# A change to a kernel

A Trainium2 kernel in raw Bass. Each change is traced through the code before it is run; then its result is given, and at the end why.

## The inputs

From the reference program:

~~~python
kernel_name = 'mk_gnn_preln_d2_gnn_r8_67fe4c'
~~~

The reference program's inputs, by name, type and shape:

~~~text
x: float32 [1024, 512]
src: int32 [33792]
dst: int32 [33792]
L0_gnn_Wq: float32 [512, 512]
L0_gnn_bq: float32 [512]
L0_gnn_Wk: float32 [512, 512]
L0_gnn_bk: float32 [512]
L0_gnn_Wv: float32 [512, 512]
L0_gnn_bv: float32 [512]
L1_gnn_alpha: float32 []
L1_gnn_W: float32 [512, 512]
L1_gnn_b: float32 [512]
~~~

## The kernel

This version passes the check below. Parts that the changes do not touch are left out, as marked.

~~~python
import concourse.bass as bass
from concourse import mybir
from contextlib import ExitStack
F32 = mybir.dt.float32
F32R = mybir.dt.float32r
BF16 = mybir.dt.bfloat16
I32 = mybir.dt.int32
I8 = mybir.dt.int8
ALU = mybir.AluOpType
ACT = mybir.ActivationFunctionType
AX = mybir.AxisListType
P = 128
N, D, E = 1024, 512, 33792
NT = N // P
KD = D // P
ET = E // P
HALF = N // 2
NEG = -1.0e6
EPS = 1e-5
SCALE = 1.0 / float(D) ** 0.5
WIN = 24
GRP = 64
NG = N // GRP
TPB = 33
WSTEP, WBACK = 4, 10
EXACT = 4096
BATCH = 4
NB = ET // BATCH
RING = 4
def window(t):
    return min(max(P * (t // TPB) + WSTEP * (t % TPB) - WBACK, 0), N - WIN)
def pieces(t):
    w = window(t)
    return [(g, max(w, GRP * g), min(w + WIN, GRP * g + GRP)) for g in range(w // GRP, (w + WIN - 1) // GRP + 1)]
FIRST = {g: min(t for t in range(ET) if any(p[0] == g for p in pieces(t))) for g in range(NG)}
LAST = {g: max(t for t in range(ET) if any(p[0] == g for p in pieces(t))) for g in range(NG)}
PLAN = [(("Ma", 0), 3, None, 0), (("Ma", 1), 0, None, 2),
        (("M", 0), 1, None, 2), (("M", 1), 1, 0, 1), (("M", 2), 1, 1, 1), (("M", 3), 0, 2, 1),
        (("g", 0), 1, 3, 3), (("G", 0), 1, 4, 2), (("u", 0), 1, 5, 2), (("G", 1), 1, 6, 2), (("G", 2), 0, 7, 2),
        (("G", 3), 0, None, 3), (("G", 4), 0, None, 3), (("G", 5), 0, None, 3), (("G", 6), 0, None, 3),
        (("G", 7), 0, None, 2),
        (("V", 0), 0, None, 4), (("V", 1), 0, None, 4), (("V", 2), 0, None, 5), (("V", 3), 0, None, 4),
        (("V", 4), 0, None, 5), (("V", 5), 0, None, 4), (("V", 6), 0, None, NB), (("V", 7), 0, None, 0)]
LATE = 3
WARM = 36
START = 1
def schedule():
    groups, at, rounds, tiles, degrees, dots = [[("splitw", 0)]], 0, 0, 0, 0, 0
    for step, norms, tile, batches in PLAN:
        group = []
        for _ in range(norms):
            group += [(what, rounds - lag) for lag, what in enumerate(("sum", "squares", "rows")) if 0 <= rounds - lag < NT]
            rounds += 1
        if step == ("M", 1):
            group.append(("gsum", 0))
        if step == ("u", 0):
            group.append(("usum", 0))
        if step in (("G", 2), ("G", 3)):
            group.append(("wv", step[1] - 2))
        if step[0] == "G" and step[1]:
            group += [("c", n) for n in (range(dots, NT) if step[1] == 2 * KD - 1 else (dots,))]
            dots = group[-1][1] + 1
        group.append(step)
        if tile is not None:
            group.append(("T", tile))
            tiles += 1
        if at < min(at + batches, NB):
            group.append(("count", at, min(at + batches, NB)))
            at = group[-1][2]
        if degrees < 2 and tiles == NT and at > LAST[NG // 2 * (degrees + 1) - 1] // BATCH + LATE:
            group.append(("deg", degrees))
            degrees += 1
        groups.append(group)
    assert at == NB and rounds == NT + 2 and dots == NT
    groups.append([("deg", q) for q in range(degrees, 2)])
    return groups
GROUPS = schedule()
STEPS = [s for group in GROUPS for s in group]
VSTEPS = [s for group in GROUPS[:1] for s in group]
VSTEPS += [s for group in GROUPS[1:] for s in sorted(group, key=lambda s: s[0] != "count")]
def kept(a, b):
    return [g for g in range(NG) if a <= LAST[g] // BATCH < b]
PROJ = [s for s in STEPS if s[0] in ("M", "u", "g", "G", "V")]
NPROJ = len(PROJ)
def hi_before(n):
    return sum(s[0] in ("M", "u", "G", "V") for s in PROJ[:n])
def gnn_kernel(nc, x_d, src_d, dst_d, wqT_d, wkT_d, wv_d, wT_d, bq_d, bk_d, bv_d, b_d, alpha_d, out_d):
    with ExitStack() as ctx:
        base = ctx.enter_context(nc.sbuf_tensor("arena", [P, 53150], F32))
        top = nc.sbuf_base
        start = top - 53150 * 4
        at = [start + (-start) % 32]
        def region(nbytes):
            a = at[0]
            at[0] += (nbytes + 31) // 32 * 32
            assert at[0] <= top, (at[0], top)
            return a
        def place(name, shape, dt, offset):
            return nc.alloc_sbuf_tensor_at(name, shape, dt, offset=offset)
        def small(name, shape, dt):
            size = 2 if dt == BF16 else 4
            for s in shape[1:]:
                size *= s
            return place(name, shape, dt, region(size))
        KB = 1024
        r_hT, r_G, r_V, r_A = (region(32 * KB) for _ in range(4))
        r_x, r_W0, r_W2, r_W1, r_R = region(16 * KB), region(16 * KB), region(16 * KB), region(16 * KB), region(8 * KB)
        hT = [place("hT_hi", [P, KD, N], F32R, r_hT), place("hT_lo", [P, KD, N], F32R, r_hT + 16 * KB)]
        agT = [place("agT_hi", [P, KD, N], F32R, r_hT), place("agT_lo", [P, KD, N], F32R, r_hT + 16 * KB)]
        GT = [place("GT_hi", [P, NT, KD, P], F32R, r_G), place("GT_lo", [P, NT, KD, P], F32R, r_G + 16 * KB)]
        h2 = [place("h2_hi", [P, NT, D], F32R, r_G), place("h2_lo", [P, NT, D], F32R, r_G + 16 * KB)]
        wq_raw = place("wq_raw", [P, KD, D], F32, r_G + 24 * KB)
        wk_raw = place("wk_raw", [P, KD, D], F32, r_G + 8 * KB)
        g_terms, u_terms = place("g_terms", [P, KD, D], F32, r_G + 16 * KB), wq_raw
        t_g = g_terms[:, 0, :]
        V = [place("V_hi", [P, NT, D], F32R, r_V), place("V_lo", [P, NT, D], F32R, r_V + 16 * KB)]
        h1 = place("h1", [P, NT, D], F32, r_V)
        wk = [place("wk_hi", [P, KD, D], F32R, r_V + 16 * KB), place("wk_lo", [P, KD, D], F32R, r_V + 24 * KB)]
        o_sb = place("o_sb", [P, NT, D], F32, r_V)
        A = place("A", [P, NT, N], F32R, r_A)
        A_f = A[:, :, :].bitcast(F32)
        A_i = A[:, :, :].bitcast(I32)
        R = place("R", [P, NT, N], I8, r_R)
        bv_sb, u_sb, uh, t_u = (place(n, [P, D], F32, r_R + 2 * KB * i) for i, n in enumerate(("bv_sb", "u_sb", "uh", "t_u")))
        xs = place("xs", [P, NT, D], F32, r_x)
        wq = [place("wq_hi", [P, KD, D], F32R, r_W0), place("wq_lo", [P, KD, D], F32R, r_W0 + 8 * KB)]
        wv = [place("wv_hi", [P, KD, D], F32R, r_W0), place("wv_lo", [P, KD, D], F32R, r_W0 + 8 * KB)]
        wv_raw = place("wv_raw", [P, KD, D], F32, r_W0 + 8 * KB)
        KEY = 1280
# ... lines 130 to 134 left out
        M = [place("M_hi", [P, KD, D], F32R, r_W2), place("M_lo", [P, KD, D], F32R, r_W2 + 8 * KB)]
# ... lines 136 to 165 left out
        bn = small("bn", [P, NT, 6], F32)
        mv = small("mv", [P, NT, 2], F32)
        xsum, xsq, nmean = (small(n, [P, NT], F32) for n in ("xsum", "xsq", "nmean"))
        nhalf = small("nhalf", [P, 1], F32)
        var_e, rstd, nmr = (small(n, [P, 2, NT], F32) for n in ("var_e", "rstd", "nmr"))
# ... lines 171 to 175 left out
        bank = [ctx.enter_context(nc.psum_tensor(f"bank{i}", [P, 512], F32)) for i in range(8)]
        def sem(name):
            return ctx.enter_context(nc.semaphore(name))
        ld_edges, ld_wv, ld_wt = (sem(n) for n in ("ld_edges", "ld_wv", "ld_wt"))
        ld_wq, ld_wk = ([sem(f"{n}{q}") for q in range(2)] for n in ("ld_wq", "ld_wk"))
        ld_x = [sem(f"ld_x{i}") for i in range(4)]
# ... lines 182 to 188 left out
        w_lo = sem("w_lo")
# ... lines 190 to 192 left out
        summed, centred, squared, stats = sem("summed"), sem("centred"), sem("squared"), sem("stats")
        normed, relu = sem("normed"), sem("relu")
        hT_ps, hT_hi, hT_lo = sem("hT_ps"), sem("hT_hi"), sem("hT_lo")
        proj, proj_hi, proj_lo = sem("proj"), sem("proj_hi"), sem("proj_lo")
# ... lines 197 to 210 left out
        def part(T, hl, *ix):
            return T[hl].__getitem__(ix)
        def f(ap):
            return ap.bitcast(F32)
        def bcast(ap, dim, n):
            return ap.unsqueeze(dim).broadcast_to([*ap.shape[:dim], n, *ap.shape[dim:]])
        def proj_index(step):
            return PROJ.index(step)
        block = ctx.enter_context(nc.Block())
        @block.sync
        def _(sp):
            for q in range(2):
                for raw, w_d, loaded in ((wq_raw, wqT_d, ld_wq), (wk_raw, wkT_d, ld_wk)):
                    sp.dma_start(raw[:, 2 * q:2 * q + 2, :],
                                 w_d[2 * q * P:(2 * q + 2) * P, :].rearrange("(k p) n -> p k n", p=P)).then_inc(loaded[q], 16)
# ... lines 226 to 228 left out
            for i in range(4):
                sp.dma_start(xs[:, 2 * i:2 * i + 2, :],
                             x_d[2 * i * P:(2 * i + 2) * P, :].rearrange("(t p) n -> p t n", p=P)).then_inc(ld_x[i], 16)
            sp.dma_start(bv_sb[:, :], bv_d.partition_broadcast(P)).then_inc(ld_bv, 16)
            sp.wait_ge(proj, KD)
            sp.dma_start(wv_raw[:, :, :], wv_d.rearrange("(k p) n -> p k n", p=P)).then_inc(ld_wv, 16)
            sp.wait_ge(proj, NPROJ)
            sp.dma_start(b_sb[:, :], b_d.partition_broadcast(P)).then_inc(ld_b, 16)
            sp.wait_ge(counts_final, 1)
            sp.wait_ge(res_ready, NT)
            sp.dma_start(wt_raw[:, :, :], wT_d.rearrange("(k p) n -> p k n", p=P)).then_inc(ld_wt, 16)
            for n, (j, cols) in enumerate(OUT):
                sp.wait_ge(out_ready, n + 1)
                sp.dma_start(out_d[j * P:(j + 1) * P, cols], o_sb[:, j, cols]).then_inc(stored, 16)
            sp.wait_ge(stored, 16 * len(OUT))
        @block.gpsimd
        def _(pool):
            chain = [0]
            def link(ins):
                chain[0] += 1
                ins.then_inc(pool_chain, 1)
                pool.wait_ge(pool_chain, chain[0])
            def weight_lo(n, hl, raw, q, done):
                ks = slice(2 * q, 2 * q + 2)
                pool.wait_ge(w_hi, n)
                nc.gpsimd.tensor_tensor(hl[1][:, ks, :], raw[:, ks, :], f(hl[0][:, ks, :]), ALU.subtract).then_inc(done, 1)
            nc.gpsimd.memset(f(ones_r[:, :]), 1.0).then_inc(consts, 1)
            nc.gpsimd.iota(iota_i[:, 0:NT * WIN], [[1, NT * WIN]], base=0, channel_multiplier=0).then_inc(consts, 1)
            nc.gpsimd.iota(win_i[:, :], [[P, ET // TPB], [WSTEP, TPB]], base=-WBACK, channel_multiplier=0).then_inc(consts, 1)
            link(nc.gpsimd.memset(ident[:, :], 0.0))
            nc.gpsimd.affine_select(out=ident[:, :], in_=ident[:, :], compare_op=ALU.not_equal, fill=1.0, base=0,
                                    pattern=[[-1, P]], channel_multiplier=1).then_inc(consts, 1)
            nc.gpsimd.memset(nhalf[:, :], -0.5).then_inc(consts, 1)
            link(nc.gpsimd.iota(iotaG[:, :, :].bitcast(I32), [[N, NT], [1, GRP]], base=0, channel_multiplier=0))
            nc.gpsimd.tensor_copy(iotaG[:, :, :], iotaG[:, :, :].bitcast(I32)).then_inc(consts, 1)
            weight_lo(4, wk, wk_raw, 1, wk_lo)
            def tile_sum(out, terms, n, done):
                pool.wait_ge(term, KD * n)
                link(nc.gpsimd.tensor_tensor(terms[:, 0:2, :], terms[:, 0:2, :], terms[:, 2:4, :], ALU.add))
                nc.gpsimd.tensor_tensor(out, terms[:, 0, :], terms[:, 1, :], ALU.add).then_inc(done, 1)
            def minus_mean(t):
                pool.wait_ge(summed, t + 1)
                nc.gpsimd.tensor_scalar(nmean[:, t:t + 1], xsum[:, t:t + 1], -1.0 / D, None, ALU.mult).then_inc(centred, 1)
            def inverse_deviation(layer, t):
                link(nc.gpsimd.tensor_tensor(rstd[:, layer, t:t + 1], var_e[:, layer, t:t + 1], nhalf[:, :], ALU.pow))
            def norm0(t):
                pool.wait_ge(squared, t + 1)
                link(nc.gpsimd.tensor_scalar(var_e[:, 0, t:t + 1], xsq[:, t:t + 1], 1.0 / D, EPS, ALU.mult, ALU.add))
                inverse_deviation(0, t)
                nc.gpsimd.tensor_tensor(nmr[:, 0, t:t + 1], nmean[:, t:t + 1], rstd[:, 0, t:t + 1], ALU.mult).then_inc(normed, 1)
            def norm1(t):
                pool.wait_ge(stats, t + 1)
                link(nc.gpsimd.tensor_scalar(var_e[:, 1, t:t + 1], mv[:, t, 1:2], EPS, None, ALU.add))
                inverse_deviation(1, t)
                nc.gpsimd.tensor_scalar(nmr[:, 1, t:t + 1], mv[:, t, 0:1], rstd[:, 1, t:t + 1], -1.0,
                                        ALU.mult, ALU.mult).then_inc(normed, 1)
            def add_bv(t):
                pool.wait_ge(relu, t + 1)
                nc.gpsimd.tensor_tensor(xs[:, t, :], xs[:, t, :], bv_sb[:, :], ALU.add).then_inc(res_ready, 1)
            pool.wait_ge(consts, 5)
            for step, n, *to in STEPS:
                if step == "sum":
                    minus_mean(n)
                elif step == "squares":
                    norm0(n)
                elif step == "wv":
                    weight_lo(5 + n, wv, wv_raw, n, wv_lo)
                elif step == "gsum":
                    tile_sum(t_g, g_terms, 1, g_sum)
                elif step == "usum":
                    tile_sum(t_u[:, :], u_terms, 2, u_sum)
                elif step == "V":
                    if n == 0:
                        pool.wait_ge(ld_bv, 16)
                    add_bv(n)
                elif step == "count":
                    for g in kept(n, to[0]):
                        pool.wait_ge(count_kept, g + 1)
                        if g == NG // 2:
                            pool.wait_ge(deg_ps, 1)
                        cols = slice(g * GRP, (g + 1) * GRP)
                        link(nc.gpsimd.tensor_tensor(dfold[:, :, :], A_f[:, 0:4, cols], A_f[:, 4:8, cols], ALU.add))
                        link(nc.gpsimd.tensor_tensor(dfold[:, 0:2, :], dfold[:, 0:2, :], dfold[:, 2:4, :], ALU.add))
                        part = slice(g % (NG // 2) * GRP, (g % (NG // 2) + 1) * GRP)
                        nc.gpsimd.tensor_tensor(dpart[:, part], dfold[:, 0, :], dfold[:, 1, :], ALU.add).then_inc(deg_part, 1)
                        pool.wait_ge(deg_part, g + 1)
            pool.wait_ge(ld_b, 32)
            link(nc.gpsimd.tensor_scalar(b_sb[:, :], b_sb[:, :], alpha[:, :], None, ALU.mult))
            def fill(i):
                if i >= 2:
                    pool.wait_ge(pT_ps, 2 * (i - 1))
                else:
                    link(nc.gpsimd.memset(pr[i][:, :], 0.0))
                nc.gpsimd.tensor_scalar(pr[i % 2][:, :], pr[i % 2][:, :], 0.0, negc[:, i:i + 1],
                                        ALU.mult, ALU.add).then_inc(filled, 1)
            pool.wait_ge(c_ready, 1)
            pool.wait_ge(proj, NPROJ)
            fill(0)
            fill(1)
            for i in range(1, NT + 2):
                if i + 1 < NT:
                    fill(i + 1)
                if i >= 2:
                    norm1(i - 2)
                    pool.wait_ge(relu, NT + i - 1)
                    link(nc.gpsimd.tensor_tensor(xs[:, i - 2, :], xs[:, i - 2, :], b_sb[:, :], ALU.add))
                    nc.gpsimd.tensor_tensor(xs[:, i - 2, :], xs[:, i - 2, :], h2f[i % 2][:, :],
                                            ALU.add).then_inc(res2_ready, 1)
        @block.scalar
        def _(act):
            act.dma_start(bqk[:, 0, :], bq_d).then_inc(ld_bqk, 16)
            act.dma_start(bqk[:, 1, :], bk_d).then_inc(ld_bqk, 16)
            act.dma_start(alpha[:, :], alpha_d.partition_broadcast(P)).then_inc(ld_b, 16)
            groups = [0]
            his = [0]
            def norm_relu(layer, t, out):
                act.wait_ge(normed, layer * NT + t + 1)
                nc.scalar.activation(out, xs[:, t, :], ACT.Relu, bias=nmr[:, layer, t:t + 1],
                                     scale=rstd[:, layer, t:t + 1]).then_inc(relu, 1)
            for step, n, *to in STEPS:
                if step == "splitw":
                    for q in range(2):
                        ks = slice(2 * q, 2 * q + 2)
                        act.wait_ge(ld_wq[q], 16)
                        nc.scalar.activation(wq[0][:, ks, :], wq_raw[:, ks, :], ACT.Copy, scale=SCALE).then_inc(w_hi, 1)
                        act.wait_ge(ld_wk[q], 16)
                        nc.scalar.activation(wk[0][:, ks, :], wk_raw[:, ks, :], ACT.Copy).then_inc(w_hi, 1)
                        if q == 0:
                            act.wait_ge(consts, 2)
                            nc.scalar.activation(iotaL[:, :, :], bcast(iota_i[:, 0:P], 2, BATCH), ACT.Copy).then_inc(tables, 1)
                            nc.scalar.activation(iotaW[:, :, :], bcast(iota_i[:, 0:NT * WIN], 2, BATCH), ACT.Copy,
                                                 bias=1.0).then_inc(tables, 1)
                    act.wait_ge(vec_ready, 1)
                    for k in range(KD):
                        nc.scalar.activation(g_terms[:, k, :], wk_raw[:, k, :], ACT.Copy,
                                             scale=bqk_s[:, 0, k:k + 1]).then_inc(term, 1)
                elif step == "usum":
                    act.wait_ge(w_lo, 3)
                    for k in range(KD):
                        nc.scalar.activation(u_terms[:, k, :], wq_raw[:, k, :], ACT.Copy,
                                             scale=bqk_s[:, 1, k:k + 1]).then_inc(term, 1)
                elif step == "sum":
                    if n % 2 == 0:
                        act.wait_ge(ld_x[n // 2], 16)
                    nc.scalar.activation(h1[:, n, :], xs[:, n, :], ACT.Copy, accum_out=xsum[:, n:n + 1]).then_inc(summed, 1)
                elif step == "squares":
                    act.wait_ge(centred, n + 1)
                    nc.scalar.activation(h1[:, n, :], xs[:, n, :], ACT.Square, bias=nmean[:, n:n + 1],
                                         accum_out=xsq[:, n:n + 1]).then_inc(squared, 1)
                elif step == "wv":
                    act.wait_ge(ld_wv, 16)
                    ks = slice(2 * n, 2 * n + 2)
                    nc.scalar.activation(wv[0][:, ks, :], wv_raw[:, ks, :], ACT.Copy).then_inc(w_hi, 1)
                elif step == "rows":
                    norm_relu(0, n, h1[:, n, :])
                elif step == "T":
                    act.wait_ge(hT_ps, n + 1)
                    nc.scalar.activation(hT[0][:, :, n * P:(n + 1) * P],
                                         bank[6 + n % 2][:, :].rearrange("p (k c) -> p k c", k=KD),
                                         ACT.Copy).then_inc(hT_hi, 1)
                elif step == "count":
                    for g in kept(n, to[0]):
                        act.wait_ge(oh_used, LAST[g] // BATCH + 1)
                        nc.scalar.activation(A[:, :, g * GRP:(g + 1) * GRP],
                                             bank[g % 2][:, :].rearrange("p (h d) -> p h d", h=NT),
                                             ACT.Copy).then_inc(count_kept, 1)
                elif step == "deg":
                    act.wait_ge(deg_ps, n + 1)
                    nc.scalar.activation(bank[6 + n][0:1, :], bank[6 + n][0:1, :], ACT.Copy,
                                         accum_out=dsum[0:1, n:n + 1]).then_inc(deg_sum, 1)
                elif step in ("M", "u", "G", "V"):
                    i = proj_index((step, n))
                    ps = bank[2 + i % 4]
                    act.wait_ge(proj, i + 1)
                    if step == "M":
                        nc.scalar.activation(M[0][:, n, :], ps[:, :], ACT.Copy).then_inc(proj_hi, 1)
                    elif step == "u":
                        nc.scalar.activation(u_sb[:, :], ps[:, :], ACT.Copy).then_inc(proj_hi, 1)
                    elif step == "G":
                        half, m = n // KD, n % KD
                        if n == 0:
                            act.wait_ge(proj_lo, proj_index(("g", 0)) + 1)
                        nc.scalar.activation(GT[0][:, 4 * half:4 * half + 4, m, :],
                                             ps[:, :].rearrange("p (t c) -> p t c", t=4),
                                             ACT.Identity, bias=g0[:, m:m + 1]).then_inc(proj_hi, 1)
                    else:
                        if n == 0:
                            act.wait_ge(c_ready, 1)
                        nc.scalar.activation(V[0][:, n, :], ps[:, :], ACT.Copy).then_inc(proj_hi, 1)
            for i in range(NT + 2):
                if 1 <= i <= NT:
                    j = i - 1
                    if j >= 2:
                        act.wait_ge(attended, j - 1)
                    for q in range(2):
                        act.wait_ge(pT_ps, 2 * j + q + 1)
                        nc.scalar.activation(pT[j % 2][0][:, 4 * q:4 * q + 4, :],
                                             bank[q][:, :].rearrange("p (b c) -> p b c", b=4),
                                             ACT.Copy).then_inc(pT_hi, 1)
                if i < NT:
                    act.wait_ge(maxed, i + 1)
                    nc.scalar.activation(pr[i % 2][:, :], pr[i % 2][:, :], ACT.Exp, bias=negmax[:, i:i + 1],
                                         accum_out=rowsum[:, i:i + 1]).then_inc(expd, 1)
                if i == 3:
                    act.wait_ge(ld_wt, 16)
                    nc.scalar.activation(wt[0][:, :, :], wt_raw[:, :, :], ACT.Copy).then_inc(w_hi, 1)
                if i >= 2:
                    j = i - 2
                    if j >= 2:
                        act.wait_ge(h2_lo, j - 1)
                        act.wait_ge(res2_ready, j - 1)
                    norm_relu(1, j, h2f[j % 2][:, :])
                    act.wait_ge(relu, NT + j + 1)
                    nc.scalar.activation(h2[0][:, j, :], h2f[j % 2][:, :], ACT.Copy).then_inc(h2_hi, 1)
            for n in range(2 * KD):
                half, m = n // KD, n % KD
                act.wait_ge(agg_ps, n + 1)
                nc.scalar.activation(agT[0][:, m, half * HALF:(half + 1) * HALF], bank[AGG_BANK[n]][:, :],
                                     ACT.Copy).then_inc(agg_hi, 1)
        @block.vector
        def _(dve):
            chain = [0]
            def link(ins):
                chain[0] += 1
                ins.then_inc(dve_chain, 1)
                dve.wait_ge(dve_chain, chain[0])
            def edge_keys():
                dve.wait_ge(ld_edges, 32)
                nc.vector.tensor_scalar(key_i[0][:, :], src_i[:, :], P - 1, None, ALU.bitwise_and)
                nc.vector.tensor_scalar(key_i[1][:, :], src_i[:, :], N - P, None, ALU.bitwise_and)
                dve.wait_ge(consts, 3)
                link(nc.vector.tensor_scalar(win0[:, :], win_i[:, :], 0.0, float(N - WIN), ALU.max, ALU.min))
                link(nc.vector.tensor_tensor(key_t[0][:, :], dst_i[:, :], win0[:, :], ALU.subtract))
                nc.vector.tensor_copy(lo_b[:, :], key_i[0][:, :])
                nc.vector.scalar_tensor_tensor(out=key_t[1][:, :], in0=key_i[1][:, :], scalar=float(WIN) / P,
                                               in1=key_t[0][:, :], op0=ALU.mult, op1=ALU.add)
                link(nc.vector.tensor_scalar(key_t[2][:, :], key_t[0][:, :], float(WIN), None, ALU.is_lt))
                link(nc.vector.scalar_tensor_tensor(out=key_t[3][:, :], in0=key_t[0][:, :], scalar=0.0,
                                                    in1=key_t[2][:, :], op0=ALU.is_ge, op1=ALU.mult))
                link(nc.vector.scalar_tensor_tensor(out=key_b[:, :], in0=key_t[1][:, :], scalar=1.0,
                                                    in1=key_t[3][:, :], op0=ALU.add, op1=ALU.mult))
                dve.wait_ge(tables, 2)
            def one_hots(a, b):
                for q in range(a, b):
                    if q >= RING:
                        dve.wait_ge(oh_used, q - RING + 1)
                    tiles = slice(BATCH * q, BATCH * q + BATCH)
                    nc.vector.tensor_tensor(ohL[:, q % RING, :, :], iotaL[:, :, :], bcast(lo_b[:, tiles], 1, P), ALU.is_equal)
                    nc.vector.tensor_tensor(ohW[:, q % RING, :, :, :].rearrange("p h d b -> p (h d) b"), iotaW[:, :, :],
                                            bcast(key_b[:, tiles], 1, NT * WIN), ALU.is_equal).then_inc(oh_ready, 1)
            def row_stats(t):
                link(nc.vector.bn_stats(bn[:, t, :], xs[:, t, :]))
                nc.vector.bn_aggr(mv[:, t, :], bn[:, t, :]).then_inc(stats, 1)
            def split_lo(n, hl, raw, ks=slice(0, KD), scale=1.0):
                dve.wait_ge(w_hi, n)
                nc.vector.scalar_tensor_tensor(out=hl[1][:, ks, :], in0=raw[:, ks, :], scalar=scale, in1=f(hl[0][:, ks, :]),
                                               op0=ALU.mult, op1=ALU.subtract).then_inc(w_lo, 1)
            for step, n, *to in VSTEPS:
                if step == "splitw":
                    split_lo(1, wq, wq_raw, slice(0, 2), SCALE)
                    split_lo(2, wk, wk_raw, slice(0, 2))
                    edge_keys()
                    dve.wait_ge(ld_bqk, 32)
                    link(nc.vector.tensor_scalar(bqk_s[:, :, :], bqk[:, :, :], SCALE, None, ALU.mult))
                    nc.vector.tensor_tensor(bprod[:, :], bqk_s[:, 0, :], bqk[:, 1, :], ALU.mult).then_inc(vec_ready, 1)
                    one_hots(0, START)
                    split_lo(3, wq, wq_raw, slice(2, 4), SCALE)
                elif step == "count":
                    one_hots(max(n, START), to[0])
                elif step in ("sum", "squares", "rows", "Ma", "gsum", "usum", "wv"):
                    pass
                elif step == "deg":
                    dve.wait_ge(deg_sum, n + 1)
                    nc.vector.tensor_reduce(dmax[0:1, n:n + 1], bank[6 + n][0:1, :], AX.X, ALU.max).then_inc(deg_max, 1)
                elif step == "T":
                    dve.wait_ge(hT_hi, n + 1)
                    hi = hT[0][:, :, n * P:(n + 1) * P]
                    nc.vector.tensor_tensor(hT[1][:, :, n * P:(n + 1) * P],
                                            bank[6 + n % 2][:, :].rearrange("p (k c) -> p k c", k=KD), f(hi),
                                            ALU.subtract).then_inc(hT_lo, 1)
                elif step == "g":
                    i = proj_index((step, n))
                    dve.wait_ge(proj, i + 1)
                    nc.vector.tensor_copy(g0[:, :], bank[2 + i % 4][:, 0:KD]).then_inc(proj_lo, 1)
                elif step == "u":
                    i = proj_index((step, n))
                    dve.wait_ge(proj_hi, hi_before(i + 1))
                    nc.vector.memset(dbad[:, :], 0.0).then_inc(proj_lo, 1)
                elif step == "c":
                    dve.wait_ge(relu, n + 1)
                    dve.wait_ge(proj_hi, hi_before(proj_index(("u", 0)) + 1))
                    link(nc.vector.tensor_tensor_reduce(out=uh[:, :], in0=h1[:, n, :], in1=u_sb[:, :], scale=1.0,
                                                        scalar=0.0, op0=ALU.mult, op1=ALU.add, accum_out=c_f[:, n:n + 1]))
                    if n == NT - 1:
                        dve.wait_ge(bb_kept, 1)
                        link(nc.vector.tensor_scalar(negc[:, :], c_f[:, :], bb[:, :], None, ALU.add))
                        nc.vector.tensor_scalar(negc[:, :], negc[:, :], -1.0, NEG, ALU.mult, ALU.add).then_inc(c_ready, 1)
                else:
                    i = proj_index((step, n))
                    ps = bank[2 + i % 4]
                    dve.wait_ge(proj_hi, hi_before(i + 1))
                    if (step, n) == ("M", 0):
                        dve.wait_ge(bb_ps, 1)
                        nc.vector.tensor_reduce(bb[:, :], bank[7][:, 0:KD], AX.X, ALU.add).then_inc(bb_kept, 1)
                    if step == "M":
                        ins = nc.vector.tensor_tensor(M[1][:, n, :], ps[:, :], f(M[0][:, n, :]), ALU.subtract)
                    elif step == "G":
                        half, m = n // KD, n % KD
                        ins = nc.vector.scalar_tensor_tensor(
                            out=GT[1][:, 4 * half:4 * half + 4, m, :], in0=ps[:, :].rearrange("p (t c) -> p t c", t=4),
                            scalar=g0[:, m:m + 1], in1=f(GT[0][:, 4 * half:4 * half + 4, m, :]),
                            op0=ALU.add, op1=ALU.subtract)
                    else:
                        ins = nc.vector.tensor_tensor(V[1][:, n, :], ps[:, :], f(V[0][:, n, :]), ALU.subtract)
                    ins.then_inc(proj_lo, 1)
            dve.wait_ge(deg_max, 2)
            nc.vector.tensor_scalar(dbad[0:1, 0:1], dsum[0:1, 0:1], dsum[0:1, 1:2], float(E), ALU.add, ALU.not_equal)
            link(nc.vector.tensor_scalar(dbad[0:1, 1:2], dmax[0:1, 0:1], dmax[0:1, 1:2], float(EXACT), ALU.max, ALU.is_ge))
            nc.vector.tensor_tensor(flag[0:1, :], dbad[0:1, 0:1], dbad[0:1, 1:2], ALU.add).then_inc(flag_ready, 1)
            dve.wait_ge(flag_ready, 1)
            general = nc.vector.value_load(flag[0:1, 0:1], min_val=0, max_val=2)
            with dve.If(general > 0):
                dve.wait_ge(res_ready, NT)
                nc.vector.tensor_scalar(gen_key[:, :].bitcast(I32), src_i[:, :], P - 1, None, ALU.bitwise_and).then_inc(gen_prep, 1)
                dve.wait_ge(gen_prep, 1)
                nc.vector.tensor_copy(gen_lo[:, :], gen_key[:, :].bitcast(I32)).then_inc(gen_prep, 1)
                dve.wait_ge(gen_prep, 2)
                nc.vector.memset(gen0[:, :], 0.0)
                nc.vector.tensor_scalar(gen_i[:, :], src_i[:, :], N - P, None, ALU.bitwise_and).then_inc(gen_prep, 1)
                dve.wait_ge(gen_prep, 3)
                nc.vector.scalar_tensor_tensor(out=gen_key[:, :], in0=gen_i[:, :], scalar=float(N) / P, in1=dst_i[:, :],
                                               op0=ALU.mult, op1=ALU.add).then_inc(gen_prep, 1)
                nc.vector.memset(dbad[:, :], 0.0).then_inc(gen_R_s, 1)
                dve.wait_ge(gen_prep, 4)
                dve.wait_ge(consts, 6)
                with dve.Fori(0, NG) as g:
                    with dve.Fori(0, (ET // 2)) as q:
# ... lines 566 to 571 left out
                        last.then_inc(gen_ready, 1)
                    nc.vector.tensor_scalar(iotaG[:, :, :], iotaG[:, :, :], float(GRP), None, ALU.add).then_inc(gen_iota, 1)
                    dve.wait_ge(gen_ps, g + 1)
                    got = bank[0][:, :].rearrange("p (h d) -> p h d", h=NT)
# ... lines 576 to 587 left out
            def degree_columns():
                for j in range(NT):
                    ins = nc.vector.tensor_tensor_reduce(
                        out=diag_d[:, :], in0=bank[6 + j // 4][:, j % 4 * P:(j % 4 + 1) * P], in1=ident[:, :], scale=1.0,
                        scalar=0.0, op0=ALU.mult, op1=ALU.add, accum_out=deg[:, j:j + 1])
                    if j < NT - 1:
                        link(ins)
                ins.then_inc(deg_kept, 1)
                dve.wait_ge(deg_kept, 1)
                link(nc.vector.tensor_scalar(deg[:, :], deg[:, :], 1.0, None, ALU.max))
                nc.vector.reciprocal(rdeg[:, :], deg[:, :]).then_inc(rdeg_ready, 1)
            degree_columns()
            def h2_lo_part(j):
                dve.wait_ge(h2_hi, j + 1)
                nc.vector.tensor_tensor(h2[1][:, j, :], h2f[j % 2][:, :], f(h2[0][:, j, :]), ALU.subtract).then_inc(h2_lo, 1)
            for i in range(NT + 2):
# ... lines 604 to 612 left out
                if i == 3:
                    dve.wait_ge(ld_b, 32)
                    dve.wait_ge(rdeg_ready, 1)
                    nc.vector.tensor_scalar(rdeg[:, :], rdeg[:, :], alpha[:, :], None, ALU.mult).then_inc(rdeg_ready, 1)
                    dve.wait_ge(ld_wt, 16)
                    split_lo(7, wt, wt_raw)
# ... lines 619 to 627 left out
                if i >= 2:
# ... lines 629 to 632 left out
                    nc.vector.scalar_tensor_tensor(out=xs[:, j, :], in0=bank[6 + j % 2][:, :], scalar=rinv[:, j:j + 1],
                                                   in1=xs[:, j, :], op0=ALU.mult, op1=ALU.add).then_inc(x2_ready, 1)
                    dve.wait_ge(x2_ready, j + 1)
                    row_stats(j)
# ... lines 637 to 653 left out
            for n, (j, cols) in enumerate(OUT):
                dve.wait_ge(res2_ready, j + 1)
                dve.wait_ge(out_ps, n + 1)
                nc.vector.scalar_tensor_tensor(out=o_sb[:, j, cols], in0=bank[OUT_BANK[n]][:, cols], scalar=rdeg[:, j:j + 1],
                                               in1=xs[:, j, cols], op0=ALU.mult, op1=ALU.add).then_inc(out_ready, 1)
        @block.tensor
        def _(pe):
# ... lines 661 to 664 left out
            def product(out, lhs, rhs, pairs, first, final):
                for k, (a, b) in enumerate(pairs):
                    mm(out, lhs[0][a], rhs[0][b], start=(first and k == 0), stop=False)
                    mm(out, lhs[0][a], rhs[1][b], start=False, stop=False)
                    last = mm(out, lhs[1][a], rhs[0][b], start=False, stop=(final and k == len(pairs) - 1))
                return last
            def three_pass(out, lhs, rhs, pairs):
                return product(out, lhs, rhs, pairs, True, True)
            def count(a, b):
                for q in range(a, b):
# ... lines 675 to 684 left out
                    last.then_inc(oh_used, 1)
            def degrees(rows, q, first, stop):
                for n, row in enumerate(rows):
                    last = mm(bank[6 + q][:, :], ones_r[:, :], row, start=(first and n == 0),
                              stop=stop and n == len(rows) - 1, skip_group_check=True)
                return last
            every = slice(None)
            def cols(k, m, width=P):
                return (every, k, slice(m * width, (m + 1) * width))
            for step, n, *to in STEPS:
# ... lines 695 to 708 left out
                elif step == "deg":
                    pe.wait_ge(deg_part, NG // 2 * (n + 1))
                    pe.wait_ge(hT_lo, NT)
                    degrees([dpart[:, :]], n, True, True).then_inc(deg_ps, 1)
                elif step == "Ma":
                    pe.wait_ge(w_lo, 2)
                    for m in (2 * n, 2 * n + 1):
                        product(bank[2 + m][:, :], wq, wk, [(cols(k, m), cols(k, 0, D)) for k in (0, 1)], True, False)
                elif step in ("M", "u", "g", "G", "V"):
# ... lines 718 to 721 left out
                    if step == "M":
                        pe.wait_ge(w_lo, 3)
                        pe.wait_ge(wk_lo, 1)
                        if n == 0:
# ... lines 726 to 741 left out
                    else:
                        if n == 0:
                            pe.wait_ge(wv_lo, 2)
                        last = three_pass(ps[:, :], hT, wv, [(cols(k, n), cols(k, 0, D)) for k in range(KD)])
                    last.then_inc(proj, 1)
            def scores(i):
                for q in range(2):
                    if i < 2:
                        pe.wait_ge(proj_lo, max(n + 1 for n in range(NPROJ) if n % 4 == 2 * i + q))
                    else:
                        pe.wait_ge(masked, 2 * (i - 2) + q + 1)
                    three_pass(bank[2 + (2 * i + q) % 4][:, :], GT, hT,
                               [((every, i, k, every), cols(k, q, HALF)) for k in range(KD)]).then_inc(scored, 1)
# ... lines 755 to 758 left out
            with pe.If(general > 0):
# ... lines 760 to 775 left out
                for h in range(NT):
# ... lines 777 to 779 left out
                    last.then_inc(gen_deg, 1)
            def aggregate(rows, groups):
                for h in rows:
                    if groups[0] == 0:
# ... lines 784 to 836 left out
            aggregate(range(NT - 2, NT), range(KD, 2 * KD))
            pe.wait_ge(w_lo, 4)
            for n, (j, part) in enumerate(OUT):
                if n % 4 == 0 and j < NT:
# ... lines 841 to 845 left out
OUT = [(j, slice(0, D)) for j in range(NT - 1)] + [(NT - 1, slice(0, D // 2)), (NT - 1, slice(D // 2, D))]
OUT_BANK = [2 + n % 4 for n in range(NT)] + [0]
AGG_BANK = [2, 3, 4, 5, 0, 1, 6, 7]
def kernel(**inputs):
# ... lines 850 to 853 left out
    def columns(v):
        return _np.asarray(v).reshape(-1, P).T
# ... lines 856 to 866 left out
    for name, a in layout.items():
        a = _np.ascontiguousarray(a)
        arrays[f"in_{name}"] = a
        args.append(nc.dram_tensor(f"in_{name}", a.shape, _mybir.dt.from_np(a.dtype), kind="ExternalInput").ap())
    out = nc.dram_tensor("out_dram", (N, D), _mybir.dt.float32, kind="ExternalOutput").ap()
# ... lines 872 to 875 left out
~~~

## The check

Each version is built for the chip and then run in the instruction-level simulator with its race detector on. The run must end, and the outputs must be finite and agree with the reference within bounds. A version can fail by a data race, a semaphore race, a deadlock, NaN or inf, wrong values, a read of memory that it has not written, or a refusal by the build. The simulator fills memory that was never written with NaN and refuses most reads of bytes that still belong to an earlier tile.

## Change 1, to the kernel above

~~~diff
--- before.py
+++ after.py
@@ -34,36 +34,35 @@
     return [(g, max(w, GRP * g), min(w + WIN, GRP * g + GRP)) for g in range(w // GRP, (w + WIN - 1) // GRP + 1)]
 FIRST = {g: min(t for t in range(ET) if any(p[0] == g for p in pieces(t))) for g in range(NG)}
 LAST = {g: max(t for t in range(ET) if any(p[0] == g for p in pieces(t))) for g in range(NG)}
-PLAN = [(("Ma", 0), 3, None, 0), (("Ma", 1), 0, None, 2),
-        (("M", 0), 1, None, 2), (("M", 1), 1, 0, 1), (("M", 2), 1, 1, 1), (("M", 3), 0, 2, 1),
-        (("g", 0), 1, 3, 3), (("G", 0), 1, 4, 2), (("u", 0), 1, 5, 2), (("G", 1), 1, 6, 2), (("G", 2), 0, 7, 2),
-        (("G", 3), 0, None, 3), (("G", 4), 0, None, 3), (("G", 5), 0, None, 3), (("G", 6), 0, None, 3),
-        (("G", 7), 0, None, 2),
-        (("V", 0), 0, None, 4), (("V", 1), 0, None, 4), (("V", 2), 0, None, 5), (("V", 3), 0, None, 4),
-        (("V", 4), 0, None, 5), (("V", 5), 0, None, 4), (("V", 6), 0, None, NB), (("V", 7), 0, None, 0)]
+PLAN = [(("Ma", 0), ["stats 0", "stats 1"], [], 0),
+        (("Ma", 1), ["stats 2", "stats 3", "rows 0"], [], 2),
+        (("M", 0), ["rows 1", "gsum 0"], [0], 2),
+        (("M", 1), ["rows 2"], [1], 2),
+        (("M", 2), ["rows 3"], [2], 1),
+        (("M", 3), ["sum 4"], [3], 2),
+        (("g", 0), [], [], 1),
+        (("G", 0), ["sum 5", "squares 4", "sum 6"], [], 2),
+        (("G", 1), ["squares 5", "rows 4", "sum 7"], [4], 3),
+        (("G", 2), ["squares 6", "rows 5", "squares 7", "rows 6"], [5, 6], 2),
+        (("G", 3), ["rows 7", "usum 0"], [7], 3),
+        (("G", 4), ["wv 0"], [], 3),
+        (("u", 0), [], [], 0),
+        (("G", 5), ["c 0", "c 1", "wv 1"], [], 2),
+        (("G", 6), ["c 2", "c 3", "c 4"], [], 1),
+        (("G", 7), ["c 5", "c 6", "c 7"], [], 2),
+        (("V", 0), [], [], 4), (("V", 1), [], [], 4), (("V", 2), [], [], 5), (("V", 3), [], [], 4),
+        (("V", 4), [], [], 5), (("V", 5), [], [], 4), (("V", 6), [], [], 66), (("V", 7), [], [], 0)]
+STATS0 = sum(s.startswith("stats") for _, others, _, _ in PLAN for s in others)
 LATE = 3
 WARM = 36
 START = 1
 def schedule():
-    groups, at, rounds, tiles, degrees, dots = [[("splitw", 0)]], 0, 0, 0, 0, 0
-    for step, norms, tile, batches in PLAN:
-        group = []
-        for _ in range(norms):
-            group += [(what, rounds - lag) for lag, what in enumerate(("sum", "squares", "rows")) if 0 <= rounds - lag < NT]
-            rounds += 1
-        if step == ("M", 1):
-            group.append(("gsum", 0))
-        if step == ("u", 0):
-            group.append(("usum", 0))
-        if step in (("G", 2), ("G", 3)):
-            group.append(("wv", step[1] - 2))
-        if step[0] == "G" and step[1]:
-            group += [("c", n) for n in (range(dots, NT) if step[1] == 2 * KD - 1 else (dots,))]
-            dots = group[-1][1] + 1
+    groups, at, tiles, degrees = [[("splitw", 0)]], 0, 0, 0
+    for step, others, transposed, batches in PLAN:
+        group = [(what, int(n)) for what, n in (s.split() for s in others)]
         group.append(step)
-        if tile is not None:
-            group.append(("T", tile))
-            tiles += 1
+        group += [("T", t) for t in transposed]
+        tiles += len(transposed)
         if at < min(at + batches, NB):
             group.append(("count", at, min(at + batches, NB)))
             at = group[-1][2]
@@ -71,7 +70,7 @@
             group.append(("deg", degrees))
             degrees += 1
         groups.append(group)
-    assert at == NB and rounds == NT + 2 and dots == NT
+    assert at == NB and tiles == NT
     groups.append([("deg", q) for q in range(degrees, 2)])
     return groups
 GROUPS = schedule()
@@ -111,7 +110,8 @@
         h2 = [place("h2_hi", [P, NT, D], F32R, r_G), place("h2_lo", [P, NT, D], F32R, r_G + 16 * KB)]
         wq_raw = place("wq_raw", [P, KD, D], F32, r_G + 24 * KB)
         wk_raw = place("wk_raw", [P, KD, D], F32, r_G + 8 * KB)
-        g_terms, u_terms = place("g_terms", [P, KD, D], F32, r_G + 16 * KB), wq_raw
+        g_terms = place("g_terms", [P, KD, D], F32, r_G + 16 * KB)
+        u_terms = place("u_terms", [P, KD, D], F32, r_V + 24 * KB)
         t_g = g_terms[:, 0, :]
         V = [place("V_hi", [P, NT, D], F32R, r_V), place("V_lo", [P, NT, D], F32R, r_V + 16 * KB)]
         h1 = place("h1", [P, NT, D], F32, r_V)
@@ -267,27 +267,29 @@
                 link(nc.gpsimd.tensor_tensor(terms[:, 0:2, :], terms[:, 0:2, :], terms[:, 2:4, :], ALU.add))
                 nc.gpsimd.tensor_tensor(out, terms[:, 0, :], terms[:, 1, :], ALU.add).then_inc(done, 1)
             def minus_mean(t):
-                pool.wait_ge(summed, t + 1)
+                pool.wait_ge(summed, t + 1 - STATS0)
                 nc.gpsimd.tensor_scalar(nmean[:, t:t + 1], xsum[:, t:t + 1], -1.0 / D, None, ALU.mult).then_inc(centred, 1)
             def inverse_deviation(layer, t):
                 link(nc.gpsimd.tensor_tensor(rstd[:, layer, t:t + 1], var_e[:, layer, t:t + 1], nhalf[:, :], ALU.pow))
             def norm0(t):
-                pool.wait_ge(squared, t + 1)
+                pool.wait_ge(squared, t + 1 - STATS0)
                 link(nc.gpsimd.tensor_scalar(var_e[:, 0, t:t + 1], xsq[:, t:t + 1], 1.0 / D, EPS, ALU.mult, ALU.add))
                 inverse_deviation(0, t)
                 nc.gpsimd.tensor_tensor(nmr[:, 0, t:t + 1], nmean[:, t:t + 1], rstd[:, 0, t:t + 1], ALU.mult).then_inc(normed, 1)
-            def norm1(t):
-                pool.wait_ge(stats, t + 1)
-                link(nc.gpsimd.tensor_scalar(var_e[:, 1, t:t + 1], mv[:, t, 1:2], EPS, None, ALU.add))
-                inverse_deviation(1, t)
-                nc.gpsimd.tensor_scalar(nmr[:, 1, t:t + 1], mv[:, t, 0:1], rstd[:, 1, t:t + 1], -1.0,
+            def norm1(layer, t):
+                pool.wait_ge(stats, layer * STATS0 + t + 1)
+                link(nc.gpsimd.tensor_scalar(var_e[:, layer, t:t + 1], mv[:, t, 1:2], EPS, None, ALU.add))
+                inverse_deviation(layer, t)
+                nc.gpsimd.tensor_scalar(nmr[:, layer, t:t + 1], mv[:, t, 0:1], rstd[:, layer, t:t + 1], -1.0,
                                         ALU.mult, ALU.mult).then_inc(normed, 1)
             def add_bv(t):
                 pool.wait_ge(relu, t + 1)
                 nc.gpsimd.tensor_tensor(xs[:, t, :], xs[:, t, :], bv_sb[:, :], ALU.add).then_inc(res_ready, 1)
             pool.wait_ge(consts, 5)
             for step, n, *to in STEPS:
-                if step == "sum":
+                if step == "stats":
+                    norm1(0, n)
+                elif step == "sum":
                     minus_mean(n)
                 elif step == "squares":
                     norm0(n)
@@ -329,7 +331,7 @@
                 if i + 1 < NT:
                     fill(i + 1)
                 if i >= 2:
-                    norm1(i - 2)
+                    norm1(1, i - 2)
                     pool.wait_ge(relu, NT + i - 1)
                     link(nc.gpsimd.tensor_tensor(xs[:, i - 2, :], xs[:, i - 2, :], b_sb[:, :], ALU.add))
                     nc.gpsimd.tensor_tensor(xs[:, i - 2, :], xs[:, i - 2, :], h2f[i % 2][:, :],
@@ -358,12 +360,13 @@
                             nc.scalar.activation(iotaL[:, :, :], bcast(iota_i[:, 0:P], 2, BATCH), ACT.Copy).then_inc(tables, 1)
                             nc.scalar.activation(iotaW[:, :, :], bcast(iota_i[:, 0:NT * WIN], 2, BATCH), ACT.Copy,
                                                  bias=1.0).then_inc(tables, 1)
+                elif step == "gsum":
                     act.wait_ge(vec_ready, 1)
                     for k in range(KD):
                         nc.scalar.activation(g_terms[:, k, :], wk_raw[:, k, :], ACT.Copy,
                                              scale=bqk_s[:, 0, k:k + 1]).then_inc(term, 1)
                 elif step == "usum":
-                    act.wait_ge(w_lo, 3)
+                    act.wait_ge(proj, KD)
                     for k in range(KD):
                         nc.scalar.activation(u_terms[:, k, :], wq_raw[:, k, :], ACT.Copy,
                                              scale=bqk_s[:, 1, k:k + 1]).then_inc(term, 1)
@@ -372,7 +375,7 @@
                         act.wait_ge(ld_x[n // 2], 16)
                     nc.scalar.activation(h1[:, n, :], xs[:, n, :], ACT.Copy, accum_out=xsum[:, n:n + 1]).then_inc(summed, 1)
                 elif step == "squares":
-                    act.wait_ge(centred, n + 1)
+                    act.wait_ge(centred, n + 1 - STATS0)
                     nc.scalar.activation(h1[:, n, :], xs[:, n, :], ACT.Square, bias=nmean[:, n:n + 1],
                                          accum_out=xsq[:, n:n + 1]).then_inc(squared, 1)
                 elif step == "wv":
@@ -479,6 +482,10 @@
             def row_stats(t):
                 link(nc.vector.bn_stats(bn[:, t, :], xs[:, t, :]))
                 nc.vector.bn_aggr(mv[:, t, :], bn[:, t, :]).then_inc(stats, 1)
+            def stats0(t):
+                if t % 2 == 0:
+                    dve.wait_ge(ld_x[t // 2], 16)
+                row_stats(t)
             def split_lo(n, hl, raw, ks=slice(0, KD), scale=1.0):
                 dve.wait_ge(w_hi, n)
                 nc.vector.scalar_tensor_tensor(out=hl[1][:, ks, :], in0=raw[:, ks, :], scalar=scale, in1=f(hl[0][:, ks, :]),
@@ -497,6 +504,8 @@
                     one_hots(max(n, START), to[0])
                 elif step in ("sum", "squares", "rows", "Ma", "gsum", "usum", "wv"):
                     pass
+                elif step == "stats":
+                    stats0(n)
                 elif step == "deg":
                     dve.wait_ge(deg_sum, n + 1)
                     nc.vector.tensor_reduce(dmax[0:1, n:n + 1], bank[6 + n][0:1, :], AX.X, ALU.max).then_inc(deg_max, 1)
~~~

### Trace

1. Hunks in order.
   - `PLAN`/`schedule`: explicit lists per group. `u` moves after `G4`, transposes move earlier, batch counts change, `STATS0` is added.
   - `u_terms` moves from `wq_raw` (r_G+24K) to r_V+24K, the bytes of `wk_lo`.
   - Pool: `summed` and `squared` waits drop by STATS0; `norm1(layer, t)`; new `stats` step.
   - ACT: the `g_terms` block becomes the `gsum` step; `usum` waits `proj` KD instead of `w_lo` 3; `centred` wait is shifted.
   - DVE: `stats0(t)` reads `xs`, writes `bn` and `mv`, and increments `stats`.

2. Schedule totals. Batch ends run 2,4,6,7,9,10,12,15,17,20,23,(u)23,25,26,28,32,36,41,45,50,54,66. ET=264, so NB=66 and `at == NB` holds. Transposes are 0,1,2,3,4,{5,6},7, eight in all. STATS0 = 4. The literal 66 in V6 equals NB.

3. Step dispatch. Could `stats` fall into DVE's final `else`, where `PROJ.index` would raise? `elif step == "stats"` precedes it. The Pool chain handles it first. The printed ACT and PE chains end in `elif step in ("M", ...)`, so they ignore it.

4. Semaphore values for layer 0.
   - `stats`: DVE gives 1..4; Pool `norm1(0,t)` waits 0+t+1 and increments `normed` to 1..4.
   - `squares` 4..7 bring `normed` to 5..8. ACT `rows` t waits t+1.
   - `sum 4` makes `summed` 1, and Pool waits 4+1-4=1. `centred` becomes 1, and ACT `squares 4` waits 1. Tile 7 waits 4 on each.
   - Layer 1: `norm1(1,0)` waits 4+0+1=5, the first later `row_stats`. The last waits 12, and 4+8 increments exist. These counts close.

5. Is `xs` loaded before each read? DVE waits `ld_x[0]` at t=0 and `ld_x[1]` at t=2; each load covers two tiles. ACT `rows` 0..3 no longer wait on `ld_x`, but `normed` follows `stats`, which follows the load. ACT waits `ld_x[2]` at sum 4 and `ld_x[3]` at sum 6. Pool `add_bv` writes `xs` after `relu` t+1, which follows the DVE read through the same chain.

6. DVE hazards. The Trainium skill's VectorE page says a same-engine read after write is not made safe by the drain. `link(nc.vector.bn_stats(...))` puts a semaphore wait before `bn_aggr`. Pool's three operations in `norm1` are linked too, and `nhalf` is covered by `consts` 5. The `mv` rewrite in layer 1 comes after Pool's layer-0 read, through `normed`, `relu` and the later phases.

7. Values. `mv` holds mean and variance; rstd = (var+EPS)^-0.5 and nmr = -mean*rstd, the formula the second layer uses. `nmean` and `xsq` for tiles 0..3 are never written; does anything read them? Only `squares` and `norm0`, called for 4..7.

8. `g_terms`, r_G+16..24K. ACT writes in group M0 after `vec_ready`. DVE reaches `vec_ready` in splitw, needing `tables` 2 and `w_hi` 2 from ACT's splitw, so no cycle. Pool waits `term` 4, then `g_sum`. `wk_raw` (r_G+8..16K) is overwritten by `GT_hi` half 1 at G4, in a later group.

9. `u_terms`, r_V+24..32K. Who still uses `wk_lo`? Pool wrote its k 2:4 half before PE's `wk_lo` wait and DVE its k 0:2 half before PE's `w_lo` 2 wait, and PE reads them in the M and Ma products. `act.wait_ge(proj, KD)` is met by M0..M3, the first four of PROJ, so those reads are complete. The `w_lo` 3 wait protected `wq_raw` from in-place overwriting; now ACT only reads it. Pool waits `term` 8, folds and raises `u_sum`. `V_lo` tile 4, the first onto these bytes, is written long after u.

10. `wq_raw`, r_G+24..32K, aliases `GT_lo` half 1, first written by DVE at G4. `usum` is in group G3, and DVE waits `proj_hi` of G4, raised by a later ACT instruction; the skill calls ACT's queue strict FIFO. That closes it.

11. Order of u. PROJ indices: g=4, G0..G4=5..9, u=10, G5..G7=11..13, V0..V7=14..21. `hi_before` is computed from PROJ. DVE and ACT walk the same order. The c steps begin in group G5, after u, and c 7 in G7 gives `c_ready` before ACT's V0 overwrites `h1`. Bank 4 (i=10) is reused by V0 (i=14), with DVE's u step still incrementing `proj_lo`.

12. Statistics pipeline deadlock? ACT: sum 4; sum 5, squares 4 (needs Pool's sum 4), sum 6; squares 5, rows 4, sum 7; squares 6, rows 5, squares 7, rows 6; rows 7. Each `centred` or `normed` wait has its Pool step earlier in the same list, and Pool waits only on ACT steps at or before its own.

13. Ring of one-hots, RING=4. Group M1 builds q=4,5, needing `oh_used` 1,2 from Ma1. M3 builds q=8, needing 5 from PE's M1 group. G3 builds q=19, needing 16, in PE's G2 group after T5 and T6; T6 reuses bank 6 from T4, whose DVE low part is in G1. G7 builds q=27, needing 24 from G5, which needs u; `usum` is already in G3. V2 builds q=40, needing 37 from PE's own V2 count, already reachable. No cycle appears.

14. Tiles and projections. T3 is in group M3 before G0; T7 is in G3 before G4. Both halves of hT exist in time. `wv` 0 and 1 give `w_hi` 5 and 6 before V0's `wv_lo` 2.

15. Degrees. LAST[7]=134, batch 33, so deg 0 needs at>36 and falls in V2 (41). PE waits `deg_part` 8, whose group 7 is kept in V1. Group 8 (last tile 150, batch 37) is kept in V2, and Pool waits `deg_ps` 1 there. PE's batch 40 may need group 8's bank, which ACT frees without Pool. No cycle.

16. Bank 7 holds the `bb` product that DVE reads at M0. T1, also bank 7, moves from group M2 to M1, ahead of that group's count. Previously PE's count of batch 4 had waited for DVE work after the `bb` read; now only an explicit wait in T would order it. PE's T lines (695 to 708) are left out, so this stays open. `bb_kept` exists and is raised by exactly that read.

17. Weighing. Every printed access closes. The riskiest new one is `u_terms` over `wk_lo`, closed by `act.wait_ge(proj, KD)`. The residue is the unseen wait of T1 on bank 7, which would be a race if missing. Forecast: it passes.

Verdict before the run: it passes the check (chance of passing: 77 in 100).

### Result

The version passed the check.

## Why change 1 passed

A near version deadlocked:

~~~text
DeadlockException: Deadlock detected!
simulate(): machine quiescent with 71 timeline(s) still parked — deadlock:
  core 0 I-168: parked on SemWait { wait: SyncWait { sync_type: semaphore, id: 139, ant_name: Some("proj"), wait_mode: sem_ge_imm, wait_value: Some(22), wait_reg: None }, receive_overhead_ns: 0 }
  core 0 I-1723: parked on SemWait { wait: SyncWait { sync_type: semaphore, id: 119, ant_name: Some("oh_ready"), wait_mode: sem_ge_imm, wait_value: Some(12), wait_reg: None }, receive_overhead_ns: 29 }
~~~

From that version to this one (the hunks that bear on the fault; one other is left out):

~~~diff
--- before.py
+++ after.py
@@ -35,22 +35,22 @@
 FIRST = {g: min(t for t in range(ET) if any(p[0] == g for p in pieces(t))) for g in range(NG)}
 LAST = {g: max(t for t in range(ET) if any(p[0] == g for p in pieces(t))) for g in range(NG)}
-PLAN = [(("Ma", 0), ["stats 0", "stats 1"], None, 0),
-        (("Ma", 1), ["stats 2", "stats 3", "rows 0"], None, 2),
-        (("M", 0), ["rows 1"], 0, 2),
-        (("M", 1), ["rows 2"], 1, 2),
-        (("M", 2), ["rows 3"], 2, 1),
-        (("M", 3), ["gsum 0"], 3, 2),
-        (("G", 0), ["sum 4", "sum 5", "squares 4"], None, 2),
-        (("g", 0), [], None, 1),
-        (("G", 1), ["sum 6", "squares 5", "rows 4"], 4, 3),
-        (("G", 2), ["sum 7", "squares 6", "rows 5"], 5, 3),
-        (("G", 3), ["squares 7", "rows 6", "usum 0"], 6, 3),
-        (("G", 4), ["rows 7", "wv 0"], 7, 3),
-        (("u", 0), [], None, 0),
-        (("G", 5), ["c 0", "c 1", "wv 1"], None, 2),
-        (("G", 6), ["c 2", "c 3", "c 4"], None, 1),
-        (("G", 7), ["c 5", "c 6", "c 7"], None, 2),
-        (("V", 0), [], None, 4), (("V", 1), [], None, 4), (("V", 2), [], None, 5), (("V", 3), [], None, 4),
-        (("V", 4), [], None, 5), (("V", 5), [], None, 4), (("V", 6), [], None, 66), (("V", 7), [], None, 0)]
+PLAN = [(("Ma", 0), ["stats 0", "stats 1"], [], 0),
+        (("Ma", 1), ["stats 2", "stats 3", "rows 0"], [], 2),
+        (("M", 0), ["rows 1", "gsum 0"], [0], 2),
+        (("M", 1), ["rows 2"], [1], 2),
+        (("M", 2), ["rows 3"], [2], 1),
+        (("M", 3), ["sum 4"], [3], 2),
+        (("g", 0), [], [], 1),
+        (("G", 0), ["sum 5", "squares 4", "sum 6"], [], 2),
+        (("G", 1), ["squares 5", "rows 4", "sum 7"], [4], 3),
+        (("G", 2), ["squares 6", "rows 5", "squares 7", "rows 6"], [5, 6], 2),
+        (("G", 3), ["rows 7", "usum 0"], [7], 3),
+        (("G", 4), ["wv 0"], [], 3),
+        (("u", 0), [], [], 0),
+        (("G", 5), ["c 0", "c 1", "wv 1"], [], 2),
+        (("G", 6), ["c 2", "c 3", "c 4"], [], 1),
+        (("G", 7), ["c 5", "c 6", "c 7"], [], 2),
+        (("V", 0), [], [], 4), (("V", 1), [], [], 4), (("V", 2), [], [], 5), (("V", 3), [], [], 4),
+        (("V", 4), [], [], 5), (("V", 5), [], [], 4), (("V", 6), [], [], 66), (("V", 7), [], [], 0)]
 STATS0 = sum(s.startswith("stats") for _, others, _, _ in PLAN for s in others)
 LATE = 3
~~~

The easiest place to break is the order of `("g", 0)` and `("G", 0)` in `PLAN`. ACT's G0 step runs `act.wait_ge(proj_lo, proj_index(("g", 0)) + 1)`. Here PROJ is M0 to M3, then g at 4, so the wait is for 5. DVE supplies four increments from the M steps and the fifth from its g step, which waits only for `proj` 5 and needs nothing from ACT's G0.

The near version puts G0 at 4 and g at 5. ACT's G0 then waits for `proj_lo` 6, while DVE sits at its own G0 in `dve.wait_ge(proj_hi, hi_before(i + 1))`, that is 5. That fifth `proj_hi` comes from the ACT instruction being held, and DVE's g step lies behind. The two queues wait on each other.

The message fits. Batches end at 11 in near group G0 and at 12 in group g. `VSTEPS` puts the count first, so DVE reached `oh_ready` 11 before stopping; the wait for 12 is likely PE's count of batch 11. The wait for `proj` 22 (NPROJ) is downstream. The two parked lines do not name the ACT and DVE pair; the code supplies it. The deciding rule is from the code: in-order queues whose waits must not depend on steps held behind those same waits.

On a chip. No chip run of this version is shown, and a pass in the simulator leaves that open.

The trace in hindsight. The forecast was right. Steps 9 and 11 carried much of it: `u_terms` waits for the four M products, and the projection order was recounted correctly. Step 11 listed "g=4, G0..G4=5..9" but never tested ACT's `proj_lo` wait at G0, the one the near version breaks; step 17's "Every printed access closes" therefore lacked that check.

Step 1 is false in "transposes move earlier": only T0 to T3 do. T4 goes from group G0 to G1, T5 from u to G2, T6 from G1 to G2 and T7 from G2 to G3, all later.

Step 16 rested on PE's left-out T lines. The run shows no race on bank 7 in the simulator, but does not show which line orders it.

To carry over. When a schedule list is reordered, recompute every wait built from `proj_index` or `hi_before`, and check that each engine reaches the step supplying the increment before any step that depends on what the waiting engine does behind that wait.
